# A change to a kernel

A Trainium2 kernel in raw Bass. Each change is traced through the code before it is run; then its result is given, and at the end why.

## The inputs

From the reference program:

~~~python
kernel_name = 'mk_xattn_seq_d4_seqx_r4_0947b1'
~~~

The reference program's inputs, by name, type and shape:

~~~text
x: float32 [4, 512, 256]
ctx_1024: float32 [4, 512, 256]
mask_BxSxS_ik0: int32 [4, 512, 512]
mask_BxSxS2_if1: int32 [4, 512, 512]
mask_BxSxS2_ik0: int32 [4, 512, 512]
L0_xattn_Wq1: float32 [16, 256, 16]
L0_xattn_Wk1: float32 [16, 256, 16]
L0_xattn_Wv1: float32 [16, 256, 16]
L0_xattn_Wq2: float32 [16, 256, 16]
L0_xattn_Wk2: float32 [16, 256, 16]
L0_xattn_Wv2: float32 [16, 256, 16]
L0_xattn_ln1_g: float32 [256]
L0_xattn_ln1_b: float32 [256]
L0_xattn_ln2_g: float32 [256]
L0_xattn_ln2_b: float32 [256]
L0_xattn_ln3_g: float32 [256]
L0_xattn_ln3_b: float32 [256]
L0_xattn_fc1_w: float32 [256, 256]
L0_xattn_fc1_b: float32 [256]
L0_xattn_fc2_w: float32 [256, 256]
L0_xattn_fc2_b: float32 [256]
L1_xattn_norm1_w: float32 [256]
L1_xattn_norm2_w: float32 [256]
L1_xattn_norm3_w: float32 [256]
L1_xattn_sa_wq: float32 [256, 256]
L1_xattn_sa_wk: float32 [256, 256]
L1_xattn_sa_wv: float32 [256, 256]
L1_xattn_sa_wo: float32 [256, 256]
L1_xattn_ca_wq: float32 [256, 256]
L1_xattn_ca_wk: float32 [256, 256]
L1_xattn_ca_wv: float32 [256, 256]
L1_xattn_ca_wo: float32 [256, 256]
L1_xattn_gate_w: float32 [8, 256]
L1_xattn_exp_w1: float32 [8, 1024, 256]
L1_xattn_exp_w2: float32 [8, 256, 1024]
L1_xattn_sh_w1: float32 [1024, 256]
L1_xattn_sh_w2: float32 [256, 1024]
L2_xattn_sa_wq: float32 [256, 256]
L2_xattn_sa_bq: float32 [256]
L2_xattn_sa_wk: float32 [256, 256]
L2_xattn_sa_bk: float32 [256]
L2_xattn_sa_wv: float32 [256, 256]
L2_xattn_sa_bv: float32 [256]
L2_xattn_sa_wo: float32 [256, 256]
L2_xattn_sa_bo: float32 [256]
L2_xattn_ca_wq: float32 [256, 256]
L2_xattn_ca_bq: float32 [256]
L2_xattn_ca_wk: float32 [256, 256]
L2_xattn_ca_bk: float32 [256]
L2_xattn_ca_wv: float32 [256, 256]
L2_xattn_ca_bv: float32 [256]
L2_xattn_ca_wo: float32 [256, 256]
L2_xattn_ca_bo: float32 [256]
L2_xattn_ff_w1: float32 [256, 1024]
L2_xattn_ff_b1: float32 [1024]
L2_xattn_ff_w2: float32 [1024, 256]
L2_xattn_ff_b2: float32 [256]
L2_xattn_ln1_g: float32 [256]
L2_xattn_ln1_b: float32 [256]
L2_xattn_ln2_g: float32 [256]
L2_xattn_ln2_b: float32 [256]
L2_xattn_ln3_g: float32 [256]
L2_xattn_ln3_b: float32 [256]
L3_xattn_Wq: float32 [256, 256]
L3_xattn_bq: float32 [256]
L3_xattn_Wk: float32 [256, 256]
L3_xattn_bk: float32 [256]
L3_xattn_Wv: float32 [256, 256]
L3_xattn_bv: float32 [256]
L3_xattn_gamma: float32 [256]
L3_xattn_beta: float32 [256]
~~~

## The kernel

This version passes the check below. Parts that the changes do not touch are left out, as marked.

~~~python
from contextlib import ExitStack
import concourse.bass as bass
from concourse import mybir
F32 = mybir.dt.float32
F32R = mybir.dt.float32r
BF16 = mybir.dt.bfloat16
I32 = mybir.dt.int32
U32 = mybir.dt.uint32
ALU = mybir.AluOpType
ACT = mybir.ActivationFunctionType
AX = mybir.AxisListType
B, S, D = 4, 512, 256
P = 128
KB = D // P
QT = S // P
NT = B * QT
E, HID = 8, 4 * D
HB = HID // P
# ... lines 19 to 25 left out
ROW_HIGH, ROW_PEN, ROW_LOW = 3, 7, 35
class Stage:
    def __init__(self, name, dk=16, causal=False, mask=None, length=False, kv="self", rms=False,
                 wo=False, bias=False, ln=True, eps=1e-5):
        self.name, self.dk, self.causal, self.mask, self.length = name, dk, causal, mask, length
        self.kv, self.rms, self.wo, self.bias, self.ln, self.eps = kv, rms, wo, bias, ln, eps
        self.heads = D // dk
        self.slot = 2 * dk
        self.per_group = P // self.slot
        self.couples = self.per_group // 2
        self.halves = QT * self.couples
    def width(self, qt):
# ... lines 38 to 44 left out
ATT = [
# ... lines 46 to 49 left out
    Stage("L2 self", mask=2, wo=True, bias=True),
    Stage("L2 cross", mask=1, kv="ctx", wo=True, bias=True),
    Stage("L3", dk=32, causal=True, kv="ctx", bias=True, eps=1e-6),
]
SL = 2 * P
# ... lines 55 to 69 stand in the diff
        total = self.start = 1 if unit == 1 else 0
        for st in ORDER:
            self.base[st] = total
            total += (per.get(st, 0) * B + (after or {}).get(st, 0)) * unit
        self.total = total
    def at(self, st, b, k):
        b, off = b if isinstance(b, tuple) else (b, 0)
        per = self.per.get(st, 0) * self.unit
        return b * per + (self.base[st] + off * per + k * self.unit)
class Tally:
    def __init__(self, sem, unit=1):
        self.sem, self.unit, self.count, self.value = sem, unit, 0, {}
    def mark(self, *key):
        self.count += self.unit
        self.value[key] = self.count
    def at(self, *key):
        return self.sem, self.value.get(key, 0)
# ... lines 87 to 89 left out
def timetable(a):
    h, out = a.halves, []
    step = h // 4
    for qt in range(QT):
        out += [(2 + qt, "on", -1, qt), (3 + qt, "ot", -1, qt), (4 + qt, "y", -1, qt),
                (qt + (5 if a.wo else 3), "ln", -1, qt)]
    for u in range(QT):
        out += [(u * h + 1, "oT", 0, u - 1), (u * h, "stack", 0, u + 3),
                (u * h, "split", 0, u + 1), (u * h + 1, "m", 0, u + 1), (u * h + 1, "mrows", 0, u + 1)]
    out += [(1, "qz", 1, 0), (4, "len", 1, 0), (7, "pen", 1, 0),
            (h + 3, "qz", 1, 1), (h + 6, "len", 1, 1), (h + 7, "pen", 1, 1)]
    out += [(1, "maskld", 1, 0), (9, "maskcv", 1, 0),
            (10, "maskld", 1, 1), (14, "maskcv", 1, 1)]
    out += [(h + 1, "q", 1, 1), (h + 2 * step, "k", 1, 1), (2 * h + 1, "V", 1, 0), (2 * h + 2 * step, "V", 1, 1)]
    out += [(2 * h + 2 + n * step, "mT", 1, n) for n in range(QT)]
    out += [(2 * h, "cnld", 2, 0), (2 * h, "tokens", 2, 0), (2 * h + 2 * step, "norms", 2, 0),
# ... lines 106 to 120 stand in the diff
    halves = ATT[int(stages[0][1:])].halves
    couples = halves // QT
    for j in range(4 * base - 6, 4 * end + 2):
        m, u = divmod(j, 4)
# ... lines 125 to 132 stand in the diff
            if there(j + 2):
# ... lines 134 to 148 stand in the diff
                if kb >= 0 and there(j):
                    yield ("PV", j, kb)
# ... lines 151 to 157 stand in the diff
    def sem(name):
        return ctx.enter_context(nc.semaphore(name))
    def signal(name, unit=1, after=None, **per):
# ... lines 161 to 167 stand in the diff
        return Tally(sem(name), unit)
    att = {f"a{n}": s for n, s in enumerate(ATT)}
    X = sb("X", [P, NT, D], F32)
    wt = sb("wt", [P, 2, KB, WEND], F32)
    wcol = sb("wcol", [P, 2, 6], F32)
    wrow = sb("wrow", [P, 2, 4, D], F32)
    raw = sb("raw", [P, 2 * KB * HID], F32)
    wcolf = sb("wcolf", [P, HB], F32)
    wrowf = sb("wrowf", [P, 3, D], F32)
    y = sb("y", [P, 2, D], F32)
    xh = sb("xh", [P, 2, D], F32)
    junk = sb("junk", [P, D], F32)
    identf = sb("identf", [P, P], F32)
# ... lines 181 to 189 left out
    keep = sb("keep", [P, 2, NT], F32)
# ... lines 191 to 200 left out
    RING = [SB[n // 2][:, n % 2, :] for n in range(4)]
# ... lines 202 to 206 left out
    c_w = [sem("c_weights0"), sem("c_weights1")]
    c_ready = sem("c_ready")
    c_blank = sem("c_blank")
    c_fixed = sem("c_fixed")
    c_static = sem("c_static")
    c_ring = tally("c_ring")
    c_rA = tally("c_rA")
    c_rD = tally("c_rD")
# ... lines 215 to 220 left out
    c_stack = [tally(f"c_stack{n}", 16) for n in range(4)]
# ... lines 222 to 235 left out
    c_mean = tally("c_mean")
    c_root = tally("c_root")
    c_centred = tally("c_centred")
    c_done = tally("c_done")
# ... lines 240 to 247 left out
    c_raw = sem("c_raw")
    c_rawb = sem("c_rawb")
# ... lines 250 to 298 left out
    def tile(b, qt):
        return X[:, bass.ds(times(b, QT, qt), 1), :].rearrange("p o d -> p (o d)")
    x_done = {}
    def wait_x(eng, st, b):
        before = ORDER[ORDER.index(st) - 1]
        if st == "a0":
# ... lines 305 to 311 stand in the diff
    def wait_weights(eng, n):
        eng.wait_ge(c_w[n % 2], 48 * (n // 2 + 1))
    def deviation(pool, st, b, qt, eps):
        r = qt % 2
# ... lines 316 to 319 left out
    def gain(pool, st, b, qt, gamma, beta):
# ... lines 321 to 323 left out
        pool.tensor_tensor(tile(b, qt), xh[:, qt % 2, :], beta, ALU.add).then_inc(c_xout.sem, 1)
# ... lines 325 to 330 left out
    def centre(dve, st, b, qt):
        r = qt % 2
        dve.wait_ge(c_rstd.sem, c_rstd.at(st, b, qt + 1))
        dve.wait_ge(c_xout.sem, c_xout.at(st, b, max(qt - 1, 0)))
        dve.tensor_scalar(xh[:, r, :], y[:, r, :], mv[:, r, 0:1], rstd[:, r, :], ALU.subtract,
                          ALU.mult).then_inc(c_xh.sem, 1)
    def load_feed(sp, st):
# ... lines 338 to 347 stand in the diff
        base = sum(B * len(s) for s in BLOCKS[:BLOCKS.index(stages)] if s[0][0] == "a")
        units = {base + n: unit for n, unit in enumerate((st, b) for st in stages for b in range(B))}
# ... lines 350 to 357 stand in the diff
        kvT = sb("kvT", [P, KB, S], F32)
        parts = sb("parts", [P, KB, 4, S], F32R)
# ... lines 360 to 369 stand in the diff
        o = sb("o", [P, 2, D], F32)
# ... lines 371 to 388 stand in the diff
        for kind, j, n in work:
            if kind == "S":
                for e in range(2):
                    ring["S", j, n, e] = len(turns)
                    turns.append((c_rD, ("S", j, n, e)))
            elif kind in RINGED:
                ring[kind, j, n] = len(turns)
                by = "D" if kind == "V" and att[units[j][0]].bias else RINGED[kind][n]
                turns.append(({"A": c_rA, "D": c_rD}[by], (kind, j, n)))
        for given, key in turns:
            c_ring.mark(*key)
# ... lines 400 to 407 stand in the diff
                c_exp.mark(j, n)
            if kind == "PV":
                c_pv.mark(j, n)
            if kind == "oT":
                c_oT.mark(j)
            if kind in "qk":
                c_hi.mark(kind, j, n)
# ... lines 415 to 421 stand in the diff
                    c_mrows[j % 2].mark(j)
            if kind == "tokens":
                a = att[units[j][0]]
                if a.length:
# ... lines 426 to 448 left out
            if kind == "ln":
                c_mean.mark(j, n)
                c_root.mark(j, n)
                c_centred.mark(j, n)
                c_done.mark(j, n)
# ... lines 454 to 459 stand in the diff
            return SB[((j - 4 * base) * halves + h) % 2]
        def halves_before(j, h, n):
            return divmod(j * halves + h - n, halves)
        def stage_of(m):
            st, b = units[m]
            return st, b, att[st], int(st[1:]) % 2
        @block.sync
        def _(sp):
            def weights(n):
                k = n % 2
                sp.dma_start(wt[:, k, :, :], io[f"w{n}"]).then_inc(c_w[k], 16)
                sp.dma_start(wcol[:, k, :], io[f"col{n}"]).then_inc(c_w[k], 16)
                sp.dma_start(wrow[:, k, :, :], io[f"row{n}"]).then_inc(c_w[k], 16)
            def same(src, count):
                return src.unsqueeze(1).to_broadcast([src.shape[0], count, src.shape[1]])
            def stack(j):
                m, u = divmod(j, 4)
                blk = u // 2
                done = c_stack[j % 4].sem
                sp.wait_ge(*c_hi.at("k", m, blk))
                sp.wait_ge(*c_rD.at("k", m, blk))
                if j >= 4 * base + 4:
                    sp.wait_ge(*c_st.at(j - 4, halves - 1))
                for n, which in enumerate((slice(1, 3), slice(0, 3, 2), slice(1, 4, 2))):
                    for t in range(2):
                        c = 64 * (u % 2) + 32 * t
                        sp.dma_start(stacks[n:P:4, 2 * u + t, :, :].bitcast(F32),
# ... lines 487 to 498 stand in the diff
                sp.wait_ge(*c_rA.at("m", j, 0))
                for t in range(2):
                    sp.dma_start(stacks[ROW_HIGH:P:32, 2 * u + t, 0, :].bitcast(F32),
                                 mrow[4 * t:4 * t + 4, j % 2, :].bitcast(F32)).then_inc(done, 16)
            if first:
                tokens = io["x"].rearrange("b (q p) d -> p (b q) d", p=P)
                sp.dma_start(X[:, 0:QT, :], tokens[:, 0:QT, :]).then_inc(c_x0, 16)
                sp.dma_start(identf[:, :], io["identf"]).then_inc(c_first, 16)
                weights(0)
                for dst, name in ((identb, "identb"), (causal, "causal"), (iota, "iota"), (gw, "gw"),
                                  (iota8, "iota8"), (norm3, "norm3")):
                    sp.dma_start(dst[(slice(None),) * len(dst.shape)], io[name]).then_inc(c_const, 16)
                sp.dma_start(X[:, QT:NT, :], tokens[:, QT:NT, :]).then_inc(c_x, 16)
                weights(1)
                sp.wait_ge(m_zero, 1)
                sp.dma_start(total[0:NT * P, :].rearrange("(p n) d -> p (n d)", p=P), raw[:, :]).then_inc(m_cleared, 16)
                sp.dma_start(total[NT * P:(NT + 2) * P, :].rearrange("(p n) d -> p (n d)", p=P), raw[:, 0:2 * D])                    .then_inc(m_cleared, 16)
# ... lines 516 to 520 left out
            sp.dma_start(stacks[ROW_PEN:P:64, :, 0, :].bitcast(F32),
                         same(fixed[0:2, 1 if length else 0, :], GS)).then_inc(c_static, 16)
            sp.wait_ge(c_static, 48 * (number + 1))
            for kind, j, n in work:
# ... lines 525 to 528 left out
                if kind == "kvld":
                    _, b, _, _ = stage_of(j)
                    sp.wait_ge(*c_ring.at("V", j - 1, 1))
                    sp.dma_start(kvT[:, :, :], io["ctxT"][b:b + 1, :, :, :]
                                 .rearrange("o p k n -> (o p) k n")).then_inc(c_kv.sem, 16)
                if kind == "cnld":
                    _, b, _, _ = stage_of(j)
                    sp.wait_ge(*c_ring.at("c", j - 1, 1))
                    sp.dma_start(cn[:, :, :], io["ctx"][b:b + 1, :, :]
                                 .rearrange("o (q p) d -> p (o q) d", p=P)).then_inc(c_cn.sem, 16)
# ... lines 539 to 548 stand in the diff
                if kind == "wload":
                    st, b, _, _ = stage_of(j)
                    before = ORDER[ORDER.index(st) - 1]
# ... lines 552 to 560 stand in the diff
                        sp.wait_ge(*c_done.at(j, t))
                    sp.dma_start(io["out"][b:b + 1, :, :].rearrange("o (q p) d -> p (o q) d", p=P),
                                 X[:, b * QT:(b + 1) * QT, :]).then_inc(c_out.sem, 16)
            if last:
                sp.wait_ge(c_out.sem, c_out.count)
        @block.gpsimd
        def _(pool):
            def scale(n):
# ... lines 569 to 575 left out
            if first:
                for s in (c_rstd, c_xout):
                    pool.sem_inc(s.sem, s.start)
                pool.memset(raw[:, :], 0.0).then_inc(m_zero, 1)
                for eps, column in eps_of.items():
                    pool.memset(column, eps)
                pool.memset(minus_half[:, :], -0.5)
# ... lines 583 to 588 stand in the diff
            pool.drain()
            pool.memset(V[:, :, :, :].rearrange("p n t (h s) -> p (n t h) s", s=slot)[:, :, a0.dk:a0.dk + 1], 1.0)\
                .then_inc(c_blank, 1)
            def first_query(j, blk):
                if j == 0 and blk == 0:
                    pool.wait_ge(c_selz, 1)
                pool.wait_ge(*c_hi.at("q", j, blk))
                pool.wait_ge(*c_rD.at("q", j, blk))
                pool.wait_ge(*c_ring.at("len", j - 1, blk))
                pool.tensor_tensor(qz[:, blk, :, :], parts[:, blk, 1::-1, 0:1].bitcast(F32).to_broadcast([P, 2, 32]),
                                   selz[:, :].unsqueeze(1).to_broadcast([P, 2, 32]), ALU.mult).then_inc(c_qz.sem, 1)
            def lengths(j, blk):
                if j == 0 and blk == 0:
                    pool.wait_ge(c_const, 96)
                pool.wait_ge(*c_rA.at("len", j, blk))
# ... lines 604 to 618 left out
                if j > base:
                    before = 4 * (j - 1) + 2 * blk + 1
                    pool.wait_ge(*c_stack[before % 4].at(before))
                pool.tensor_scalar(pen[:, blk, :], iota[0:8, :], lens[:, blk, 0:1], lens[:, blk, 2:3], ALU.is_ge, ALU.mult)\
                    .then_inc(c_pen.sem, 1)
            for kind, j, n in work:
# ... lines 625 to 628 left out
                if kind == "wscale":
                    st, _, _, _ = stage_of(j)
                    scale(int(st[1:]) + 1)
                if kind == "tokens":
                    st, b, a, _ = stage_of(j)
                    tiles = X[:, b * QT:(b + 1) * QT, :]
# ... lines 635 to 640 stand in the diff
                        pool.wait_ge(*c_cn.at(j))
                        pool.tensor_tensor(cn[:, :, :], cn[:, :, :], keep[:, 1, b * QT:(b + 1) * QT].unsqueeze(2)
                                           .to_broadcast([P, QT, D]), ALU.mult).then_inc(c_cs.sem, 1)
                if kind == "norms":
                    st, b, a, _ = stage_of(j)
# ... lines 646 to 648 left out
                    pool.tensor_tensor(xs[:, :, :], X[:, b * QT:(b + 1) * QT, :],
                                       rs4[:, :].unsqueeze(2).to_broadcast([P, QT, D]), ALU.mult)\
                        .then_inc(c_normed.sem, 1)
                if kind == "maskcv":
                    pool.wait_ge(*c_mask.at(j, n))
# ... lines 654 to 671 stand in the diff
                n = ring[key]
                if n >= 3:
                    given, before = turns[n - 3]
                    pe.wait_ge(*given.at(*before))
            def key_scores(j, h):
                m, u = divmod(j, 4)
                _, _, a, _ = stage_of(m)
# ... lines 679 to 689 left out
            def key_penalties(j, h):
                m, u = divmod(j, 4)
                _, _, a, _ = stage_of(m)
                kb, _ = divmod(h, couples)
# ... lines 694 to 708 left out
            def query_scores(j, n):
                m, u = divmod(j, 4)
                _, _, a, _ = stage_of(m)
# ... lines 712 to 728 left out
            def outputs(j, kb):
                m, u = divmod(j, 4)
                _, _, a, _ = stage_of(m)
# ... lines 732 to 747 left out
            for kind, j, n in work:
# ... lines 749 to 810 left out
                if kind == "len":
                    pe.wait_ge(*c_qz.at(j, n))
                    pe.wait_ge(*c_hi.at("k", j, n))
                    pe.wait_ge(*c_rD.at("k", j, n))
# ... lines 815 to 820 stand in the diff
                        last = pe.transpose(out[:, g * P:(g + 1) * P], oT[:, g, n * P:(n + 1) * P], identf[:, :])
                if kind == "ot":
                    pe.wait_ge(*c_rD.at("on", j, n))
                    for kb in range(KB):
                        last = pe.transpose(out[:, kb * P:(kb + 1) * P], o[:, n % 2, kb * P:(kb + 1) * P],
                                            identf[:, :])
                if kind == "y":
                    pe.wait_ge(*c_rA.at("ot", j, n))
# ... lines 829 to 831 left out
                last.then_inc(c_ring.sem, 1)
        @block.scalar
        def _(act):
# ... lines 835 to 837 left out
            for kind, j, n in work:
                if kind == "exp":
                    m, u = divmod(j, 4)
                    _, _, a, _ = stage_of(m)
# ... lines 842 to 846 left out
                    act.activation(probT[:, kb % 2, 2 * p:2 * p + 2, q0:S], scores_bank(j, n)[:, :, q0:S], ACT.Exp,
                                   bias=0.0, scale=-1.0).then_inc(c_exp.sem, 1)
                if kind == "oT":
                    m, u = divmod(j, 4)
                    act.wait_ge(*c_pv.at(j, QT - 1))
                    if u == 0:
                        act.wait_ge(*c_ring.at("on", m - 1, QT - 1))
                    act.activation(oT[:, u, :], OB[:, :], ACT.Copy).then_inc(c_oT.sem, 1)
                if kind == "m":
                    act.wait_ge(*c_ring.at("m", j, 0))
                    act.wait_ge(*c_mrows[j % 2].at(j - 2))
                    act.activation(mrow[:, j % 2, :], bank("m", j, 0)[0:8, :], ACT.Copy).then_inc(c_rA.sem, 1)
                if kind == "len":
# ... lines 860 to 865 stand in the diff
                if kind == "x" and n == 0:
                    act.wait_ge(*c_ring.at("x", j, 0))
                    if a.rms:
                        act.wait_ge(c_ready, int(st[1:]) + 1)
                        act.activation(xT[:, 0, :], bank("x", j, 0)[:, :], ACT.Identity, bias=0.0,
                                       scale=wcol[:, k, 4:5]).then_inc(c_rA.sem, 1)
                    else:
                        act.activation(xT[:, 0, :], bank("x", j, 0)[:, :], ACT.Copy).then_inc(c_rA.sem, 1)
                if kind == "c" and n == 0:
                    act.wait_ge(*c_ring.at("c", j, 0))
                    act.activation(kvT[:, 0, :], bank("c", j, 0)[:, :], ACT.Copy).then_inc(c_rA.sem, 1)
                if kind in ("q", "k"):
                    col = n + (KB if kind == "k" else 0)
                    act.wait_ge(*c_ring.at(kind, j, n))
                    if n == 0 and kind == "q":
                        act.wait_ge(c_ready, int(st[1:]) + 1)
                    if j > base:
                        before = 4 * (j - 1) + 2 * n + 1
                        act.wait_ge(*c_stack[before % 4].at(before))
                    act.activation(parts[:, n, high[kind], :], bank(kind, j, n)[:, :], ACT.Identity,
                                   bias=wcol[:, k, col:col + 1], scale=1.0).then_inc(c_hi.sem, 1)
                if kind == "V" and not a.bias:
                    if j == base and n == 0:
                        act.wait_ge(c_blank, number + 1)
                    act.wait_ge(*c_ring.at("V", j, n))
                    act.activation(V[:, j % 2, 2 * n:2 * n + 2, :].rearrange("p t (h s) -> p t h s", s=slot)
                                   [:, :, :, 0:a.dk],
                                   bank("V", j, n)[:, :].rearrange("p (t h s) -> p t h s", t=2, s=a.dk), ACT.Copy)\
                        .then_inc(c_rA.sem, 1)
                if kind == "mT":
                    act.wait_ge(*c_ring.at("mT", j, n))
                    act.activation(maskT[:, j % 2, n, :], bank("mT", j, n)[:, :], ACT.Copy).then_inc(c_rA.sem, 1)
                if kind == "ot":
                    act.wait_ge(*c_ring.at("ot", j, n))
                    act.wait_ge(*c_ring.at("y", j, n - 2))
                    act.activation(oTn[:, n % 2, :, :].rearrange("p k n -> p (k n)"), bank("ot", j, n)[:, 0:D],
# ... lines 902 to 908 stand in the diff
                dve.drain()
                dve.bn_aggr(mv[:, r, :], bn[:, r, :]).then_inc(c_mean.sem, 1)
            if first:
                for s in (c_var, c_xh, c_tlow, c_wlow, c_low, c_hD):
# ... lines 913 to 919 left out
            for kind, j, n in work:
                if kind == "S":
                    m, u = divmod(j, 4)
                    _, _, a, _ = stage_of(m)
# ... lines 924 to 927 left out
                    for e in range(2):
                        out = negm[:, j % 3, qt, 2 * p + e:2 * p + e + 1]
                        sc = bank("S", j, n, e)[:, 0:w]
                        dve.wait_ge(*c_ring.at("S", j, n, e))
# ... lines 932 to 936 left out
                        least.then_inc(c_rD.sem, 1)
                if kind == "split":
                    apart = 8 // group
                    dve.wait_ge(*c_ring.at("m", j - 2, 0))
                    dve.drain()
                    dve.tensor_scalar(mx[:, j % 2, :, 0:8:apart], negm[:, j % 3, :, :], -1.0, None, ALU.mult)
                    dve.drain()
# ... lines 944 to 950 stand in the diff
                if kind == "tokens" and a.length:
                    wait_x(dve, st, b)
                    dve.tensor_reduce(amax[:, which, :], X[:, b * QT:(b + 1) * QT, :], AX.X, ALU.max,
                                      apply_absolute_value=True)
# ... lines 955 to 957 left out
                if kind == "norms":
# ... lines 959 to 961 left out
                    dve.tensor_scalar(ms[:, :], ss[:, :], 1.0 / D, 1e-5, ALU.mult, ALU.add).then_inc(c_sums.sem, 1)
                if kind == "x" and n == 1:
                    dve.wait_ge(*c_ring.at("x", j, 1))
# ... lines 965 to 973 left out
                if kind in ("q", "k"):
                    col = n + (KB if kind == "k" else 0)
# ... lines 976 to 982 left out
                if kind == "V" and a.bias:
# ... lines 984 to 986 left out
                    dve.tensor_tensor(V[:, j % 2, 2 * n:2 * n + 2, :].rearrange("p t (h s) -> p t h s", s=slot)
# ... lines 988 to 990 left out
                                      .to_broadcast([P, 2, heads, a.dk]), ALU.add).then_inc(c_rD.sem, 1)
                if kind == "on":
                    view = bank("on", j, n)[:, :].rearrange("p (h s) -> p h s", s=slot)
                    dve.wait_ge(*c_ring.at("on", j, n))
                    dve.reciprocal(rinv[:, :, :], view[:, :, a.dk:a.dk + 1])
                    dve.drain()
                    if a.wo:
                        dve.wait_ge(*c_ring.at("ot", j, n - 2))
                    given = o[:, n % 2, :].rearrange("p (h s) -> p h s", s=a.dk)
                    share = rinv[:, :, :].to_broadcast([P, heads, a.dk])
                    if a.length:
                        dve.scalar_tensor_tensor(out=given, in0=view[:, :, 0:a.dk],
                                                 scalar=keep[:, which, b * QT + n:b * QT + n + 1], in1=share,
                                                 op0=ALU.mult, op1=ALU.mult).then_inc(c_rD.sem, 1)
                    else:
                        dve.tensor_tensor(given, view[:, :, 0:a.dk], share, ALU.mult).then_inc(c_rD.sem, 1)
# ... lines 1007 to 1013 stand in the diff
                    if not a.ln:
                        dve.tensor_tensor(tile(b, n), out, tile(b, n), ALU.add).then_inc(c_rD.sem, 1)
                    else:
# ... lines 1017 to 1027 stand in the diff
        st = stages[0]
        f = FEED[st]
        def sb(name, shape, dt):
            return mem.enter_context(nc.sbuf_tensor(f"{name}_{st}", shape, dt))
        tokens = sb("tokens", [P, 2, KB, B * S], F32R)
# ... lines 1033 to 1036 left out
        def w1(part, kb, n):
            c = kb * f.hb * P + n * P
            return weights[:, part, c:c + P]
        def w2(part, n):
            c = KB * f.hb * P + n * D
# ... lines 1042 to 1051 stand in the diff
                if n >= 1:
                    gain(pool, st, (n - 1) // QT, (n - 1) % QT, wrowf[:, 1, :], wrowf[:, 2, :])
        @block.tensor
        def _(pe):
# ... lines 1056 to 1067 left out
            for m in range(f.blocks + f.ahead):
                if m < f.blocks:
                    unit, n = m // f.hb, m % f.hb
                    bank = RING[m % 4]
# ... lines 1072 to 1081 left out
                if i >= 0:
                    unit, n = i // f.hb, i % f.hb
                    pe.wait_ge(c_low.sem, c_low.at(st, 0, i + 1))
                    for t in range(QT):
                        if n == 0:
                            pe.wait_ge(c_hD.sem, c_hD.at(st, 0, max(unit - 1, 0) * QT + (t + 1 if unit else 0)))
                        for a, c in PARTS:
                            last = pe.matmul(OUTS[t][:, 0:D], hidden[:, i % 4, a, t * P:(t + 1) * P],
                                             w2(c, n), start=(n == 0 and (a, c) == PARTS[0]),
                                             stop=(n == f.hb - 1 and (a, c) == PARTS[-1]))
                        if n == f.hb - 1:
# ... lines 1093 to 1099 stand in the diff
                if j == 0:
                    act.wait_ge(c_raw, landed)
                if j < f.chunks:
                    act.activation(weights[:, 0, chunk(j)], raw[:, chunk(j)], ACT.Copy).then_inc(c_whigh.sem, 1)
                act.wait_ge(c_turned.sem, c_turned.at(st, 0, j + 1))
                act.activation(tokens[:, 0, kb, b * S:(b + 1) * S], RING[j % 4], ACT.Copy).then_inc(c_thigh.sem, 1)
# ... lines 1106 to 1113 left out
        def _(dve):
            def add(unit):
                for t in range(QT):
                    n = unit * QT + t
# ... lines 1118 to 1134 stand in the diff
                dve.wait_ge(c_thigh.sem, c_thigh.at(st, 0, j + 1))
                dve.scalar_tensor_tensor(
                    out=tokens[:, 1, kb, b * S:(b + 1) * S], in0=RING[j % 4],
                    scalar=1.0, in1=tokens[:, 0, kb, b * S:(b + 1) * S].bitcast(F32),
                    op0=ALU.mult, op1=ALU.subtract).then_inc(c_tlow.sem, 1)
# ... lines 1140 to 1152 left out
    def routed_block(mem):
# ... lines 1154 to 1158 left out
        def sb(name, shape, dt):
            return mem.enter_context(nc.sbuf_tensor(f"{name}_moe", shape, dt))
        tokens = sb("tokens", [P, 2, KB, B * S], F32R)
# ... lines 1162 to 1196 left out
        def xs(b):
# ... lines 1198 to 1228 left out
        def _(sp):
# ... lines 1230 to 1245 left out
        def _(pool):
# ... lines 1247 to 1293 left out
        def _(pe):
# ... lines 1295 to 1306 left out
            def first_layer(s):
                i, q = step(s)
                bank = RING[s % 3]
# ... lines 1310 to 1379 left out
            def inverses(k):
                pe.wait_ge(m_onehot, k + 1)
                _, _, lane, pair = onehot(k)
# ... lines 1383 to 1414 left out
        def _(act):
# ... lines 1416 to 1422 left out
            def scale_out(i):
# ... lines 1424 to 1426 left out
                for j in range(2):
                    last = act.activation(scaled(i, j), tile_out(i, j), ACT.Identity, bias=0.0,
                                          scale=slot_gate[:, 2 * i + j:2 * i + j + 1])
# ... lines 1430 to 1433 left out
            for j in range(QT * KB):
# ... lines 1435 to 1441 left out
                act.activation(tokens[:, 0, kb, b * S:(b + 1) * S], RING[j % 4], ACT.Identity, bias=0.0,
                               scale=norm3[:, kb:kb + 1]).then_inc(m_thigh, 1)
            act.wait_ge(m_gap, 1)
            act.activation(gap[:, 1, :], gap[:, 0, :], ACT.Exp).then_inc(m_gate, 1)
            for s in range(STEPS):
# ... lines 1447 to 1453 left out
                if 0 <= nxt < TILES:
                    whigh(nxt, at)
                    if at == ROWS_AT:
                        act.wait_ge(m_rows, nxt + 1)
                        for kb in range(KB):
                            act.activation(rowsT[:, nxt % 2, 0, kb, :], TURN[:, kb * SL:(kb + 1) * SL], ACT.Identity,
                                           bias=0.0, scale=norm3[:, kb:kb + 1]).then_inc(m_rowhigh, 1)
# ... lines 1461 to 1464 left out
        def _(dve):
# ... lines 1466 to 1554 left out
            def onehots(k):
                c, n = divmod(k * QT, NT)
                number, weight, lane, _ = onehot(k)
# ... lines 1558 to 1648 left out
    for stages in BLOCKS:
# ... lines 1650 to 1656 left out
def kernel(**inputs):
# ... lines 1658 to 1691 left out
    for st, w1, b1, w2, b2, g, be in (
            ("f0", v[L0 + "fc1_w"].T, v[L0 + "fc1_b"], v[L0 + "fc2_w"].T, v[L0 + "fc2_b"],
             v[L0 + "ln3_g"], v[L0 + "ln3_b"]),
            ("f2", v[L2 + "ff_w1"], v[L2 + "ff_b1"], v[L2 + "ff_w2"], v[L2 + "ff_b2"],
             v[L2 + "ln3_g"], v[L2 + "ln3_b"])):
# ... lines 1697 to 1718 left out
    io = {name: nc.dram_tensor(f"in_{name}", a.shape, mybir.dt.from_np(a.dtype), kind="ExternalInput").ap()
          for name, a in arrays.items()}
    io["out"] = nc.dram_tensor("out", (B, S, D), F32, kind="ExternalOutput").ap()
# ... lines 1722 to 1725 left out
~~~

## The check

Each version is built for the chip and then run in the instruction-level simulator with its race detector on. The run must end, and the outputs must be finite and agree with the reference within bounds. A version can fail by a data race, a semaphore race, a deadlock, NaN or inf, wrong values, a read of memory that it has not written, or a refusal by the build. The simulator fills memory that was never written with NaN and refuses most reads of bytes that still belong to an earlier tile. The race detector takes semaphore waits and drains, with what follows from them, as order. Queue order serves between TensorE's matmuls and transposes, except in the row-tile case below; on another engine it does not order a compute instruction's write after an earlier compute instruction's read, whatever the distance. It also counts as data races, when nothing orders them, two engines on one PSUM bank and 32-partition quadrant, reads included; two matmuls from different row tiles of one tiling mode into one bank and quadrant; and two Pool instructions in which different Q7 cores both read or both write the same 16 partitions, the cores being counted from each operand's start partition. A wait on an engine's compute instruction covers its earlier compute instructions. Most reads of SBUF or PSUM bytes last written under another tensor's name are refused, padding included.

## Change 1, to the kernel above

~~~diff
--- before.py
+++ after.py
@@ -55,15 +55,15 @@
 TILES = (2 * NT * P + E * (SL - 1)) // SL
 HALVES = 2 * TILES
 class Feed:
-    def __init__(self, hb, masked=False):
-        self.hb, self.masked = hb, masked
+    def __init__(self, hb):
+        self.hb = hb
         self.width = hb * P * 2 * KB
         self.chunks = self.width // S
         self.blocks = QT * hb
         self.ahead = 2
-FEED = {"f0": Feed(D // P, masked=True), "f2": Feed(HB)}
+FEED = {"f2": Feed(HB)}
 ORDER = ["a0", "a1", "f0", "a2", "a3", "moe", "a4", "a5", "f2", "a6"]
-BLOCKS = [["a0", "a1"], ["f0"], ["a2", "a3"], ["moe"], ["a4", "a5"], ["f2"], ["a6"]]
+BLOCKS = [["a0", "a1", "a2", "a3"], ["moe"], ["a4", "a5"], ["f2"], ["a6"]]
 class Signal:
     def __init__(self, sem, per, unit=1, after=None):
         self.sem, self.per, self.unit, self.base = sem, per, unit, {}
@@ -106,15 +106,19 @@
             (2 * h + 3 * step, "kvld", 2, 0), (3 * h, "x", 2, 0), (3 * h, "x", 2, 1)]
     out += [(3 * h + step, "c", 2, 0), (3 * h + step, "c", 2, 1), (3 * h + 2 * step, "q", 2, 0),
             (3 * h + 3 * step, "k", 2, 0)]
+    out += [(9, "fx", -1, 0), (10, "fx", -1, 1), (13, "fh", -1, 0), (15, "fh", -1, 1)]
+    out += [(18 + 2 * qt, "fy", -1, qt) for qt in range(QT)] + [(19 + 2 * qt, "fl", -1, qt) for qt in range(QT)]
     out += [(0, "wload", 0, 0), (1, "wscale", 0, 0), (2 * h + 3, "rawload", 0, 0)]
     return out
-def wanted(work, a, st, b, first):
+RAW = {"a0": "f0", "a2": "moe", "a4": "f2"}
+def wanted(work, a, st, b):
     n = int(st[1:])
     return {"ot": a.wo, "y": a.wo, "ln": a.ln, "len": a.length, "qz": a.length, "pen": a.length, "maskld": a.mask is not None,
             "maskcv": a.mask is not None, "mT": a.mask is not None, "cnld": a.kv == "mctx",
             "c": a.kv == "mctx", "kvld": a.kv == "ctx", "tokens": a.rms or a.length, "norms": a.rms,
+            "fx": n == 1, "fh": n == 1, "fy": n == 1, "fl": n == 1,
             "wload": b == 1 and 1 <= n < len(ATT) - 1, "wscale": b == 2 and n < len(ATT) - 1,
-            "rawload": b == 2 and first and st != "a6"}.get(work, True)
+            "rawload": b == 2 and st in RAW}.get(work, True)
 def schedule(stages, base):
     units = [(st, b) for st in stages for b in range(B)]
     end = base + len(units)
@@ -125,8 +129,9 @@
         def there(g):
             return base <= g // 4 < end
         beside = {}
-        for t, work, ahead, n in timetable(ATT[int(stages[0][1:])]):
-            beside.setdefault(t, []).append((work, ahead, n))
+        for st in stages:
+            for t, work, ahead, n in timetable(ATT[int(st[1:])]):
+                beside.setdefault(t, []).append((st, work, ahead, n))
         for h in range(halves):
             if there(j):
                 yield ("ST", j, h)
@@ -134,15 +139,15 @@
                 yield ("S", j + 2, h)
             if there(j):
                 yield ("exp", j, h)
-            for work, ahead, n in beside.get(u * halves + h, []):
+            for of, work, ahead, n in beside.get(u * halves + h, []):
                 if work in ("oT", "stack", "split", "m", "mrows"):
-                    if there(4 * m + n):
+                    if of == stages[0] and there(4 * m + n):
                         yield (work, 4 * m + n, 0)
                     continue
                 k = m + ahead
                 if base <= k < end:
                     st, b = units[k - base]
-                    if wanted(work, ATT[int(st[1:])], st, b, st == stages[0]):
+                    if st == of and wanted(work, ATT[int(st[1:])], st, b):
                         yield (work, k, n)
             kb = h // couples - 1
             if h % couples == 0:
@@ -151,7 +156,7 @@
                 if kb < 0 and there(j - 1):
                     yield ("PV", j - 1, QT - 1)
 RINGED = {"x": "AD", "c": "AD", "q": "DD", "k": "DD", "V": "AA", "len": "AA", "m": "AA", "on": "DDDD",
-          "ot": "AAAA", "y": "DDDD", "mT": "AAAA"}
+          "ot": "AAAA", "y": "DDDD", "mT": "AAAA", "fx": "AD", "fh": "AA", "fy": "DDDD"}
 def build(nc, io, ctx):
     def sb(name, shape, dt):
         return ctx.enter_context(nc.sbuf_tensor(name, shape, dt))
@@ -161,7 +166,7 @@
         out = {}
         for key, n in per.items():
             for st in ORDER:
-                if st == key or (key == "feed" and st[0] == "f"):
+                if st == key or (key == "feed" and st in FEED):
                     out[st] = n(st) if callable(n) else n
         return Signal(sem(name), out, unit, after)
     def tally(name, unit=1):
@@ -305,7 +310,7 @@
             eng.wait_ge(*((c_x0, 16) if type(b) is int and b == 0 else (c_x, 16)))
         elif before == "moe":
             eng.wait_ge(m_x, b + 1)
-        elif before[0] == "f":
+        elif before in FEED:
             eng.wait_ge(c_xout.sem, c_xout.at(before, b, QT))
         else:
             eng.wait_ge(*x_done[before, b, QT - 1])
@@ -338,10 +343,10 @@
         if st == "moe":
             sp.dma_start(raw[:, :], io["moew"][E:E + 1, :, :].rearrange("o p n -> (o p) n")).then_inc(c_raw, 16)
             return
-        f = FEED[st]
-        sp.dma_start(wcolf[:, 0:f.hb], io[f"{st}col"]).then_inc(c_rawb, 16)
+        hb = D // P if st == "f0" else HB
+        sp.dma_start(wcolf[:, 0:hb], io[f"{st}col"]).then_inc(c_rawb, 16)
         sp.dma_start(wrowf[:, :, :], io[f"{st}row"]).then_inc(c_rawb, 16)
-        sp.dma_start(raw[:, 0:f.width], io[f"{st}w"]).then_inc(c_raw, 16)
+        sp.dma_start(raw[:, 0:hb * P * 2 * KB], io[f"{st}w"]).then_inc(c_raw, 16)
     def attention_block(mem, stages):
         def sb(name, shape, dt):
             return mem.enter_context(nc.sbuf_tensor(f"{name}_{stages[0]}", shape, dt))
@@ -350,8 +355,8 @@
         a0 = att[stages[0]]
         heads, slot, group, couples, halves = a0.heads, a0.slot, a0.per_group, a0.couples, a0.halves
         first, last = stages[0] == ORDER[0], stages[-1] == ORDER[-1]
-        length = a0.length
-        masked = a0.mask is not None
+        length = any(att[st].length for st in stages)
+        masked = any(att[st].mask is not None for st in stages)
         number = sum(s[0][0] == "a" for s in BLOCKS[:BLOCKS.index(stages)])
         xs = sb("xs", [P, QT, D], F32)
         xT = sb("xT", [P, KB, S], F32)
@@ -360,10 +365,10 @@
         high, low = {"q": 1, "k": 2}, {"q": 0, "k": 3}
         stacks = sb("stacks", [P, GS, 2, S], F32R)
         Q, K = stacks[:, :, 0, :], stacks[:, :, 1, :]
-        fixed = sb("fixed", [32, 2, S], F32)
+        narrow = sb("narrow", [64, 2, S], F32R)
+        mrow, fixed = narrow[0:8, :, :], narrow[32:64, :, :].bitcast(F32)
         negm = sb("negm", [P, 3, QT, group], F32)
         mx = sb("mx", [P, 2, QT, 32], F32R)
-        mrow = sb("mrow", [8, 2, S], F32R)
         V = sb("V", [P, 2, QT, SLOTS], F32)
         probT = sb("probT", [P, 2, group, S], F32)
         oT = sb("oT", [P, G, S], F32)
@@ -371,18 +376,22 @@
         oTn = sb("oTn", [P, 2, KB, P], F32)
         rinv = sb("rinv", [P, heads, 1], F32)
         if masked:
-            maski = sb("maski", [P, 2, S], I32)
+            ints = sb("ints", [P, QT, D], F32)
+            maski = ints[:, :, :].rearrange("p q d -> p (q d)").bitcast(I32).rearrange("p (q n) -> p q n", q=2)
             maskb = sb("maskb", [P, 2, QT, S], BF16)
             maskT = sb("maskT", [P, 2, QT, S], BF16)
-            maskS = sb("maskS", [P, 2, QT, S], BF16)
+            swapped = sb("swapped", [P, 4 * S], F32)
+            maskS = swapped[:, :].bitcast(BF16).rearrange("p (m q n) -> p m q n", m=2, q=QT)
         if length:
-            cn = sb("cn", [P, QT, D], F32)
+            cn = ints
+            tables = swapped[0:8, :].rearrange("p (t k n) -> p t k n", t=2, k=KB)
+            pen, energy = tables[:, 0, :, :].bitcast(F32R), tables[:, 1, :, :]
             amax = sb("amax", [P, 2, QT], F32)
             qz = sb("qz", [P, KB, 2, 32], F32R)
-            energy = sb("energy", [8, KB, S], F32)
             iota = sb("iota", [16, S], F32)
             lens = sb("lens", [8, KB, 4], F32)
-            pen = sb("pen", [8, KB, S], F32R)
+        x2T = xs[:, :, :].rearrange("p q d -> p (q d)").rearrange("p (k n) -> p k n", k=KB)
+        hT = [o[:, :, :].rearrange("p r d -> p (r d)"), oTn[:, :, :, :].rearrange("p r k n -> p (r k n)")]
         block = mem.enter_context(nc.Block())
         work = list(schedule(stages, base))
         ring, turns = {}, []
@@ -400,8 +409,11 @@
             given.mark(*key)
         def bank(*key):
             return RB[ring[key] % 3]
-        def stack_transfers():
-            return 9 if length else 7
+        def fresh(j):
+            m = j // 4
+            return length and not att[units[m][0]].length and att[units[m - 1][0]].length
+        def stack_transfers(j):
+            return 9 if att[units[j // 4][0]].length or fresh(j) else 7
         for kind, j, n in work:
             if kind == "exp":
                 c_st.mark(j, n)
@@ -415,7 +427,7 @@
             if kind == "split":
                 c_split.mark(j)
             if kind == "stack":
-                for _ in range(stack_transfers()):
+                for _ in range(stack_transfers(j)):
                     c_stack[j % 4].mark(j)
             if kind == "mrows":
                 for _ in range(2):
@@ -454,6 +466,12 @@
                 x_done[(*units[j], n)] = c_done.at(j, n)
                 if last and n == QT - 1:
                     c_out.mark(j)
+            if kind == "fl":
+                c_mean.mark("f0", j, n)
+                c_root.mark("f0", j, n)
+                c_centred.mark("f0", j, n)
+                c_done.mark("f0", j, n)
+                x_done["f0", units[j][1], n] = c_done.at("f0", j, n)
             if kind == "y" and not att[units[j][0]].ln:
                 x_done[(*units[j], n)] = c_rD.at("y", j, n)
         def scores_bank(j, h):
@@ -487,12 +505,16 @@
                                      parts[c:c + 32, blk, which, :].bitcast(F32)).then_inc(done, 16)
                 sp.dma_start(stacks[ROW_HIGH:P:32, 2 * u:2 * u + 2, 0, :].bitcast(F32),
                              same(fixed[0:4, 0, :], 2)).then_inc(done, 16)
-                if length:
+                if att[units[m][0]].length:
                     sp.wait_ge(*c_pen.at(m, blk))
                     for t in range(2):
                         c = 4 * (u % 2) + 2 * t
                         sp.dma_start(stacks[ROW_PEN:P:64, 2 * u + t, 1, :].bitcast(F32),
                                      pen[c:c + 2, blk, :].bitcast(F32)).then_inc(done, 16)
+                elif fresh(j):
+                    for t in range(2):
+                        sp.dma_start(stacks[ROW_PEN:P:64, 2 * u + t, 1, :].bitcast(F32), fixed[0:2, 0, :])\
+                            .then_inc(done, 16)
             def minimum_rows(j):
                 u = j % 4
                 done = c_mrows[j % 2].sem
@@ -539,10 +561,14 @@
                 if kind == "maskld":
                     _, b, a, _ = stage_of(j)
                     sp.wait_ge(*c_maskb.at(*((j, 0) if n else (j - 1, 1))))
+                    if n == 0 and fresh(4 * j):
+                        sp.wait_ge(*c_ring.at("c", j - 1, 1))
                     sp.dma_start(maski[:, :, :], io[f"mask{a.mask}"][b:b + 1, n * 2 * P:(n + 1) * 2 * P, :]
                                  .rearrange("o (q p) n -> p (o q) n", p=P)).then_inc(c_mask.sem, 16)
                 if kind == "mT" and n == QT - 1:
                     sp.wait_ge(*c_rA.at("mT", j, n))
+                    if fresh(4 * j):
+                        sp.wait_ge(*c_stack[3].at(4 * j - 1))
                     for r in range(2):
                         sp.dma_start(maskS[64 * r:64 * r + 64, j % 2, :, :],
                                      maskT[64 - 64 * r:128 - 64 * r, j % 2, :, :]).then_inc(c_swap.sem, 16)
@@ -552,9 +578,12 @@
                     sp.wait_ge(*x_done[f"a{int(st[1:]) - 1}", B - 1, QT - 1])
                     weights(int(st[1:]) + 1)
                 if kind == "rawload":
-                    if first:
+                    st, _, _, _ = stage_of(j)
+                    if st == "a0":
                         sp.wait_ge(m_cleared, 32)
-                    load_feed(sp, ORDER[ORDER.index(stages[-1]) + 1])
+                    if st == "a2":
+                        sp.wait_ge(*c_rD.at("fy", base + 7, QT - 1))
+                    load_feed(sp, RAW[st])
                 if kind == "ln" and last and n == QT - 1:
                     _, b, _, _ = stage_of(j)
                     for t in range(QT):
@@ -583,6 +612,7 @@
                 pool.drain()
             pool.memset(fixed[:, 0, :], 0.0)
             pool.memset(fixed[:, 1, :], 1.0).then_inc(c_fixed, 1)
+            pool.drain()
             if first:
                 scale(0)
             pool.memset(V[:, :, :, :], 0.0)
@@ -635,6 +665,7 @@
                     if a.rms:
                         wait_x(pool, st, b)
                         pool.wait_ge(*c_ring.at("x", j - 1, 1))
+                        pool.wait_ge(*c_ring.at("fh", j - 3, 1))
                         pool.tensor_tensor(xs[:, :, :], tiles, tiles, ALU.mult).then_inc(c_squares.sem, 1)
                     if a.kv == "mctx":
                         pool.wait_ge(*c_keep.at(j))
@@ -654,18 +685,22 @@
                     pool.wait_ge(*c_rD.at("S", 4 * (j - 2) + 3, halves - 1, 1))
                     pool.tensor_scalar(maskb[:, j % 2, 2 * n:2 * n + 2, :], maski[:, :, :], 0.0, BIG, ALU.is_equal, ALU.mult)\
                         .then_inc(c_maskb.sem, 1)
-                if kind == "ln":
+                if kind in ("ln", "fl"):
                     st, b, a, k = stage_of(j)
                     r = n % 2
-                    pool.wait_ge(*c_mean.at(j, n))
+                    key = (j, n) if kind == "ln" else ("f0", j, n)
+                    gamma, beta = (wrow[:, k, 2, :], wrow[:, k, 3, :]) if kind == "ln" else (wrowf[:, 1, :], wrowf[:, 2, :])
+                    if kind == "fl" and j == base + 4 and n == 0:
+                        pool.wait_ge(c_rawb, 32)
+                    pool.wait_ge(*c_mean.at(*key))
                     pool.tensor_tensor(ve[:, r, :], mv[:, r, 1:2], eps_of[a.eps], ALU.add)
                     pool.drain()
                     pool.tensor_tensor(rstd[:, r, :], ve[:, r, :], minus_half[:, 0:1], ALU.pow)\
                         .then_inc(c_root.sem, 1)
-                    pool.wait_ge(*c_centred.at(j, n))
-                    pool.tensor_tensor(xh[:, r, :], xh[:, r, :], wrow[:, k, 2, :], ALU.mult)
+                    pool.wait_ge(*c_centred.at(*key))
+                    pool.tensor_tensor(xh[:, r, :], xh[:, r, :], gamma, ALU.mult)
                     pool.drain()
-                    pool.tensor_tensor(tile(b, n), xh[:, r, :], wrow[:, k, 3, :], ALU.add).then_inc(c_done.sem, 1)
+                    pool.tensor_tensor(tile(b, n), xh[:, r, :], beta, ALU.add).then_inc(c_done.sem, 1)
         @block.tensor
         def _(pe):
             def bank_free(*key):
@@ -815,6 +850,26 @@
                     for part, other in PARTS:
                         last = pe.matmul(out[0:32, :], qz[:, n, part, :], parts[:, n, (high, low)[other]["k"], :],
                                          start=((part, other) == PARTS[0]), stop=((part, other) == PARTS[-1]))
+                if kind == "fx":
+                    if n == 0:
+                        pe.wait_ge(*c_done.at(j, QT - 1))
+                    for qt in range(QT):
+                        last = pe.transpose(out[:, qt * P:(qt + 1) * P], X[:, b * QT + qt, n * P:(n + 1) * P],
+                                            identf[:, :])
+                if kind == "fh":
+                    if n == 0:
+                        pe.wait_ge(c_raw, 16)
+                        pe.wait_ge(*c_rA.at("fx", j, 0))
+                        pe.wait_ge(*c_rD.at("fx", j, 1))
+                    for kb in range(KB):
+                        last = pe.matmul(out[:, :], raw[:, kb * D + n * P:kb * D + (n + 1) * P], x2T[:, kb, :],
+                                         start=(kb == 0), stop=(kb == KB - 1))
+                if kind == "fy":
+                    if n == 0:
+                        pe.wait_ge(*c_rA.at("fh", j, 1))
+                    for kb in range(KB):
+                        last = pe.matmul(out[:, 0:D], hT[kb][:, n * P:(n + 1) * P], raw[:, (KB + kb) * D:(KB + kb + 1) * D],
+                                         start=(kb == 0), stop=(kb == KB - 1))
                 if kind == "on":
                     pe.wait_ge(*c_oT.at(4 * j + 3))
                     for g in range(G):
@@ -860,6 +915,15 @@
                     act.wait_ge(*c_ring.at("len", j, n))
                     act.wait_ge(*c_pen.at(j - 1, n))
                     act.activation(energy[:, n, :], bank("len", j, n)[0:8, :], ACT.Copy).then_inc(c_rA.sem, 1)
+                if kind == "fx" and n == 0:
+                    act.wait_ge(*c_ring.at("fx", j, 0))
+                    act.activation(x2T[:, 0, :], bank("fx", j, 0)[:, :], ACT.Copy).then_inc(c_rA.sem, 1)
+                if kind == "fh":
+                    act.wait_ge(*c_ring.at("fh", j, n))
+                    if n == 0:
+                        act.wait_ge(c_rawb, 32)
+                    act.activation(hT[n], bank("fh", j, n)[:, :], ACT.Relu, bias=wcolf[:, n:n + 1], scale=1.0)\
+                        .then_inc(c_rA.sem, 1)
                 if kind not in ("x", "c", "q", "k", "V", "mT", "ot"):
                     continue
                 st, b, a, k = stage_of(j)
@@ -902,7 +966,7 @@
                                    ACT.Copy).then_inc(c_rA.sem, 1)
         @block.vector
         def _(dve):
-            def moments_of(j, n):
+            def moments_of(n):
                 r = n % 2
                 dve.drain()
                 dve.bn_stats(bn[:, r, :], y[:, r, :])
@@ -944,7 +1008,7 @@
                     dve.scalar_tensor_tensor(out=mx[:, j % 2, :, 1:8:apart], in0=negm[:, j % 3, :, :], scalar=-1.0,
                                              in1=mx[:, j % 2, :, 0:8:apart].bitcast(F32), op0=ALU.mult,
                                              op1=ALU.subtract).then_inc(c_split.sem, 1)
-                if kind not in ("tokens", "norms", "x", "c", "q", "k", "V", "len", "on", "y", "ln"):
+                if kind not in ("tokens", "norms", "x", "c", "q", "k", "V", "on", "y", "ln", "fx", "fy", "fl"):
                     continue
                 st, b, a, k = stage_of(j)
                 which = int(st[1:])
@@ -1007,7 +1071,7 @@
                     if not a.wo:
                         dve.drain()
                         dve.tensor_tensor(y[:, n % 2, :], o[:, n % 2, :], tile(b, n), ALU.add)
-                        moments_of(j, n)
+                        moments_of(n)
                 if kind == "y":
                     dve.wait_ge(*c_ring.at("y", j, n))
                     out = bank("y", j, n)[:, 0:D]
@@ -1017,11 +1081,26 @@
                         dve.tensor_tensor(junk[:, :], out, wrow[:, k, 1, :], ALU.add).then_inc(c_rD.sem, 1)
                         dve.drain()
                         dve.tensor_tensor(y[:, n % 2, :], junk[:, :], tile(b, n), ALU.add)
-                        moments_of(j, n)
-                if kind == "ln":
+                        moments_of(n)
+                if kind == "fx" and n == 1:
+                    dve.wait_ge(*c_ring.at("fx", j, 1))
+                    dve.tensor_copy(x2T[:, 1, :], bank("fx", j, 1)[:, :]).then_inc(c_rD.sem, 1)
+                if kind == "fy":
+                    dve.wait_ge(*c_ring.at("fy", j, n))
+                    if n == 0:
+                        dve.wait_ge(c_rawb, 32)
+                    dve.tensor_tensor(junk[:, :], bank("fy", j, n)[:, 0:D], wrowf[:, 0, :], ALU.add)\
+                        .then_inc(c_rD.sem, 1)
+                    dve.drain()
+                    dve.scalar_tensor_tensor(out=y[:, n % 2, :], in0=junk[:, :],
+                                             scalar=keep[:, 0, b * QT + n:b * QT + n + 1], in1=tile(b, n),
+                                             op0=ALU.mult, op1=ALU.add)
+                    moments_of(n)
+                if kind in ("ln", "fl"):
                     r = n % 2
-                    dve.wait_ge(*c_root.at(j, n))
-                    dve.wait_ge(*c_done.at(j, n - 2))
+                    key = (j,) if kind == "ln" else ("f0", j)
+                    dve.wait_ge(*c_root.at(*key, n))
+                    dve.wait_ge(*c_done.at(*key, n - 2))
                     dve.tensor_scalar(xh[:, r, :], y[:, r, :], mv[:, r, 0:1], rstd[:, r, :], ALU.subtract,
                                       ALU.mult).then_inc(c_centred.sem, 1)
     def feed_block(mem, stages):
@@ -1042,10 +1121,10 @@
             return weights[:, part, c:c + D]
         def chunk(q):
             return slice(q * S, (q + 1) * S)
-        landed = 16 if st == "f0" else 48
+        landed = 48
         @block.gpsimd
         def _(pool):
-            pool.wait_ge(c_rawb, 32 if st == "f0" else 64)
+            pool.wait_ge(c_rawb, 64)
             for n in range(NT + 1):
                 if n < NT:
                     deviation(pool, st, n // QT, n % QT, 1e-5)
@@ -1093,7 +1172,7 @@
                             last.then_inc(c_h.sem, 1)
         @block.scalar
         def _(act):
-            act.wait_ge(c_rawb, 32 if st == "f0" else 64)
+            act.wait_ge(c_rawb, 64)
             wait_x(act, st, B - 1)
             for j in range(QT * KB):
                 b, kb = j // KB, j % KB
@@ -1118,17 +1197,13 @@
                     dve.wait_ge(c_h.sem, c_h.at(st, 0, unit * QT + t + 1))
                     dve.tensor_tensor(junk[:, :], OUTS[t][:, 0:D], wrowf[:, 0, :], ALU.add).then_inc(c_hD.sem, 1)
                     dve.drain()
-                    if f.masked:
-                        dve.scalar_tensor_tensor(out=y[:, t % 2, :], in0=junk[:, :], scalar=keep[:, 0, n:n + 1],
-                                                 in1=X[:, n, :], op0=ALU.mult, op1=ALU.add)
-                    else:
-                        dve.tensor_tensor(y[:, t % 2, :], junk[:, :], X[:, n, :], ALU.add)
+                    dve.tensor_tensor(y[:, t % 2, :], junk[:, :], X[:, n, :], ALU.add)
                     moments(dve, st, unit, t)
                     if n >= 1:
                         centre(dve, st, (n - 1) // QT, (n - 1) % QT)
                 if unit == QT - 1:
                     centre(dve, st, unit, QT - 1)
-            dve.wait_ge(c_rawb, 32 if st == "f0" else 64)
+            dve.wait_ge(c_rawb, 64)
             wait_x(dve, st, B - 1)
             for j in range(QT * KB):
                 b, kb = j // KB, j % KB
~~~

### Trace

1. Hunks in order.
 - `Feed` loses `masked`, `FEED` loses f0, and `BLOCKS` merges a0 to a3.
 - `timetable` gains fx/fh/fy/fl. `wanted` and `schedule` tag entries by stage. `RINGED` gains three kinds.
 - Signals and `wait_x` test `in FEED`. `load_feed` computes `hb` itself.
 - `narrow` holds mrow and fixed. `ints` holds maski and cn. `swapped` holds maskS, pen and energy. `x2T` lies on xs, and `hT` on o and oTn.
 - `fresh` and `stack_transfers(j)` appear, with marks for fl and a zero penalty DMA.
 - There are waits in maskld, mT, rawload and tokens, and a Pool drain after the fixed memsets.
 - Pool, PE, ACT and DVE get code for f0. The feed block's constants become 48 and 64.

2. Timetable by hand. With dk=16, slot is 32, per_group 4, couples 2, halves 8, so h=8 and one unit has 32 steps. For unit 4 (a1, b0) the new work runs at m=5: ln ends by t=8, fx at 9 and 10, fh at 13 and 15, fy at 18 to 24, fl at 19 to 25. All is below 32. For the last unit, 7, it is at m=8, inside the block. The tail cut at `4 * end + 2` touches only a3, whose work ends by t=8. Does a2 get its input early enough? x and tokens for unit 8 come at m=6, and `x_done["f0", 0, 3]` is met at m=5. Unit 11 needs f0 of unit 7 at m=8 and asks at m=9. No cycle appears.

3. Ring counts. fx 0 is evacuated by ACT with `c_rA`, fx 1 by DVE with `c_rD`, fh by ACT, and fy by DVE on the junk write. That matches "AD", "AA", "DDDD". Each engine walks the same `work`, so marks and increments keep one order.

4. x2T on xs. PE reads xs for x(j+2) at m=j, t=24. ACT and DVE write x2T for fx(j) at m=j+1, t=9 and 10, after `c_ring.at("fx", ...)`, and a later PE instruction covers the earlier PE reads. Pool overwrites xs at tokens(j+3), t=16 of m=j+1, after `c_ring.at("fh", j - 3, 1)`. Fh 1 stands at t=15, so it precedes. For unit 8 the key is fh(5), at m=6; for unit 11 it is absent and unit 10's wait already covered fh(7).

5. hT on o and oTn. ACT writes after ring fh, behind PE's `c_done.at(j, QT - 1)`, which follows every on, ot, y and ln of that unit. The next on by DVE comes after DVE has waited for ring fy 3. The next ot by ACT waits for a later PE instruction. Both reuses are ordered. Shapes are [P,512] each.

6. Weights. w1 at `kb * D + n * P` equals kb*256+n*128, as the old `w1` with hb=2; w2 at `(KB + kb) * D` equals 512+kb*256. All operands are F32 and the output is at most 512 columns, one bank. a0 b2 loads raw (c_raw 16, c_rawb 32); a2 b2 loads moe after `c_rD.at("fy", base + 7, QT - 1)`, hence after the last PE read of raw; c_raw is 32, then 48 with f2. c_rawb is 64 at f2. The wrowf reload is in a later block.

7. Layer norm buffers. y[0] is read by fl 0 at t=19 and rewritten by fy 2 at t=22 after `dve.drain()`. mv[0] is read by Pool before `c_root`, which DVE waits for in fl 0. For n=0 `c_done.at("f0", j, -2)` is 0, so is xh[0] free? DVE waits for c_root of fl 0, and Pool issued that after its ln 2 and 3, which a wait on Pool covers. junk is followed by drains on both sides. The X write follows fy's PE work, behind the fx reads. The eps of a1 stands in a line left out; the f0 norm used 1e-5, the default.

8. pen and energy against maskS. swapped has 8192 bytes: 4096 for pen, or m=0, and 4096 for energy, or m=1. The first maskS write is for unit 8 at m=7, t=24. `fresh(32)` holds, and SP waits for `c_stack[3].at(31)`. Could stacks 28 to 30 still be reading pen? `c_rA.at("mT", 8, 3)` comes from a PE instruction after ST of 28 to 30, which need those stacks; PE's own stack waits are in left-out lines of the passing code. Unit 9 follows on SP.

9. cn against maski. cn of unit 7 is transposed at m=5; maskld(8,0) at m=7 waits for `c_ring.at("c", 7, 1)`. The read view is of the same tensor, and the DMA fills it all: 2*512 int32 is 4 KiB.

10. Penalty row after a1. The Q side is 1 for the whole block since `length` is true. K still holds a1's penalties, unless cleared. Stacks 32 to 35 write `fixed[0:2, 0, :]` to slots 2u and 2u+1, all eight slots, and later units leave the zeros. Counts are 6+1+2=9, matching `stack_transfers`. The write follows `c_st.at(j - 4, ...)`. `fresh` never indexes a missing unit: in block a0 the first stage has length, in others `length` is false.

11. narrow. fixed is at partitions 32 to 63, so its memset runs on Q7 cores counted from 32, while the memset of V covers 32 to 63 with other cores. The added `pool.drain()` stands between them and before `scale(0)`. For the first block, the drain after minus_half stands ahead of it. fixed serves DMAs, which may start at any partition, and mrow stays at 0 to 7.

12. Space. Against the old a2 block, which had maskb, maskT, maskS and maski: iota 2048, qz 512, amax and lens 64 are added, and narrow saves 4096. The total falls.

13. Weight slots. wload at a2 b1 (m=9) waits for a1's last tile, done at m=8; scale(3) at m=10, t=1 precedes a3's q at t=28. The kvT load for unit 12 waits for V of unit 11.

14. Left-out lines: whether the score functions test `a.mask` or the block-wide `masked` cannot be read; each fetches `a` by `stage_of(m)`, which fits a per-stage test. PE's `b` and `out` for fx are set in left-out lines too.

15. Weighing. No printed line yields a fault. The riskiest access is maskS over pen, closed by `sp.wait_ge(*c_rA.at("mT", j, n))` with the c_stack wait. The remaining risk is in unseen block-wide flags. The forecast is a pass.

Verdict before the run: it passes the check (chance of passing: 77 in 100).

### Result

The version passed the check. It also gave the right result on a Trainium2 chip.

## Why change 1 passed

A near version failed with a data race:

~~~text
RaceCondition: Serialization hazard (Pool instruction with Q7 core 0 writing SBUF partitions 32-47 then Pool instruction with Q7 core 2 writing SBUF partitions 32-47): the earlier instruction is Pool instruction #10 and engine Pool is only synchronized with Pool instructions through #8 when the current instruction issues; two Q7 cores both reading, or both writing, the same 16 SBUF partitions at the same time can corrupt data and hang the Pool engine (seen on trn2 hardware). Make the Pool engine wait for the earlier instruction's completion before it issues the current one.
Earlier instruction:
[cut]
~~~

From that version to this one:

~~~diff
--- before.py
+++ after.py
@@ -613,4 +613,5 @@
             pool.memset(fixed[:, 0, :], 0.0)
             pool.memset(fixed[:, 1, :], 1.0).then_inc(c_fixed, 1)
+            pool.drain()
             if first:
                 scale(0)
~~~

`fixed` used to be its own tensor of 32 partitions. It is now `narrow[32:64, :, :]`, so its Pool memsets start at partition 32. By the rule stated under the check, Q7 cores are counted from the operand's start partition: core 0 writes partitions 32-47 there and core 1 writes 48-63. `pool.memset(V[:, :, :, :], 0.0)` covers all 128 partitions from start 0, so core 2 writes 32-47.

The GPSIMD page says that consecutive Pool instructions are no barrier between cores. Issue order therefore does not separate these two writes. The added `pool.drain()` does.

Without that line, the near version stopped at core 0 writing partitions 32-47, then core 2 writing the same ones. The earlier instruction is #10, with Pool synchronised only through #8. Instruction #10 is likely the second `fixed` memset, and the drain after `minus_half` likely accounts for #8. The later instruction is cut from the message. It is likely the `V` memset or an instruction in `scale(0)`, whose body is left out. The drain stands before both.

Before the change a separate `fixed` of 32 partitions most likely began at partition 0, where the cores match those of `V`. The rule comes from the message and the text of the check, with the page's warning behind it.

The trace in hindsight. The forecast was right. Step 11 decided it: it set the `fixed` memsets, counted from 32, against the `V` memset and placed the added `pool.drain()` between them and before `scale(0)`. Step 15 ranked maskS over pen as the riskiest access instead, an overlap that steps 8 and 15 close with `c_rA.at("mT", j, n)` and the stack wait. Step 8 leaned on left-out PE stack waits, and its `fresh(32)` on left-out stage definitions; step 14 left the mask tests and the setting of `b` and `out` open. The pass shows that these bring no fault in the simulated run.

To carry over. When a small tensor is moved to a nonzero start partition inside a shared one, recount the Q7 cores of each Pool instruction on it and look for a drain or wait before the next Pool instruction that covers the same partitions from another start.
